# A change to a kernel

A Trainium2 kernel in raw Bass. Each change is traced through the code before it is run; then its result is given, and at the end why.

## The inputs

From the reference program:

~~~python
kernel_name = 'mk_vit_tower_d1_tok_img768_r4_a71a41'
~~~

The reference program's inputs, by name, type and shape:

~~~text
x: float32 [32, 3, 96, 96]
L0_tok_W: float32 [192, 768]
L0_tok_b: float32 [192]
L0_attn_ln1_w: float32 [192]
L0_attn_ln1_b: float32 [192]
L0_attn_ln2_w: float32 [192]
L0_attn_ln2_b: float32 [192]
L0_attn_decay: float32 [192]
L0_attn_first: float32 [192]
L0_attn_Wk_a: float32 [192, 192]
L0_attn_Wv_a: float32 [192, 192]
L0_attn_Wr_a: float32 [192, 192]
L0_attn_Wo_a: float32 [192, 192]
L0_attn_Wk_f: float32 [768, 192]
L0_attn_Wv_f: float32 [192, 768]
L0_attn_Wr_f: float32 [192, 192]
L0_ffn_norm1_w: float32 [192]
L0_ffn_norm1_b: float32 [192]
L0_ffn_qkv_w: float32 [576, 192]
L0_ffn_qkv_b: float32 [576]
L0_ffn_proj_w: float32 [192, 192]
L0_ffn_proj_b: float32 [192]
L0_ffn_norm2_w: float32 [192]
L0_ffn_norm2_b: float32 [192]
L0_ffn_w_gate: float32 [192, 8]
L0_ffn_W1: float32 [8, 192, 768]
L0_ffn_b1: float32 [8, 768]
L0_ffn_W2: float32 [8, 768, 192]
L0_ffn_b2: float32 [8, 192]
~~~

## The kernel

This version passes the check below. Parts that the changes do not touch are left out, as marked.

~~~python
from contextlib import ExitStack
import concourse.bass as bass
from concourse import mybir
F32 = mybir.dt.float32
I32 = mybir.dt.int32
U32 = mybir.dt.uint32
ALU = mybir.AluOpType
ACT = mybir.ActivationFunctionType
AX = mybir.AxisListType
B, NT, C = 32, 36, 192
TOK = B * NT
PD = 768
KP = PD // 128
G = 4
GI = B // G
GT = GI * NT
T = 96
GTILES = GT // T
TILES = TOK // T
C1 = C - 128
HID = 768
HB = HID // 128
NH, HD = 12, 16
HS = 3
NS = NH // HS
E = 8
MT = (2 * TOK + E * 127) // 128
# ... lines 28 to 47 left out
VAT = {name: 2 * i for i, name in enumerate(CHAN)}
# ... lines 49 to 59 stand in the diff
        for p in pairs[1:]:
            out.append([("score", p), ("value", p - 1)])
        out.append([("value", pairs[-1])])
        return out
    def back(g):
        return [[("proj", g), ("stats", "g", g)], [("apply", "g", g), ("turn", "g", g), ("logits", g)]]
    def weave(*lists):
        out, n = [], max(len(x) for x in lists)
        at = [0] * len(lists)
        for i in range(n):
            for k, x in enumerate(lists):
                while at[k] < (i + 1) * len(x) / n:
                    out += x[at[k]]
                    at[k] += 1
# ... lines 74 to 83 stand in the diff
    return s
WKV_PARTS = 7
def jobs_of(step):
    kind, x = step[0], step[-1]
    tiles = range(GTILES * x, GTILES * (x + 1))
    if kind == "tok":
        return [("tok", t) for t in tiles]
    if kind == "turn":
        return [("turn", step[1], x, b) for b in range(2)]
    if kind == "kvr":
# ... lines 94 to 101 stand in the diff
        return [("s", x), ("v", x)]
# ... lines 103 to 105 left out
        return [("proj", t) for t in tiles]
    if kind == "logits":
# ... lines 108 to 118 stand in the diff
    STEPS = schedule()
# ... lines 120 to 123 left out
    APPLIED = [s[1:] for s in STEPS if s[0] == "apply"]
    TURNED = [s[1:] for s in STEPS if s[0] == "turn"]
    assert LNS and len(set(JOBS)) == len(JOBS)
    ctx = ExitStack()
    with ctx:
        def sb(name, shape, dt=F32):
            return ctx.enter_context(nc.sbuf_tensor(name, shape, dt))
        def sem(name):
            return ctx.enter_context(nc.semaphore(name))
        ARENA = 2 * E * HID + E * HB * C
# ... lines 134 to 146 left out
        W2 = arena[:, 2 * E * HID:ARENA].rearrange("p (e n) -> p e n", e=E)
        patch = sb("patch", [128, G * KP * GT])
        XP = patch[:, :].rearrange("p (g k t) -> p g k t", g=G, k=KP)
        KE = [patch[:, i * GI * NH * NT:(i + 1) * GI * NH * NT] for i in range(2)]
        ffn = sb("ffn", [128, HB * GT + GTILES * C + 2 * HID])
        KF = ffn[:, 0:HB * GT].rearrange("p (m t) -> p m t", m=HB)
# ... lines 153 to 160 left out
        HTB = KVRW[:, :, :].rearrange("p b n -> p (b n)").rearrange("p (r b t) -> p r b t", r=2, b=2)
# ... lines 162 to 168 left out
        H = sb("h", [T, TILES, C])
        X = sb("x", [T, TILES, C])
        XH = sb("xh", [T, 2 * GTILES, C])
        HT = sb("ht", [128, 2, 2, GT])
        ST = sb("st", [T, TILES, 6])
        MV = sb("mv", [T, TILES, 2])
        VA = sb("va", [T, G, 2, GTILES])
        RS = sb("rs", [T, G, 2, GTILES])
        QT = sb("qt", [128, 2, 2, GT + 32])
        KT = sb("kt", [128, 2, 2, GT])
        HR = sb("hr", [128, 2, 2, 2 * HS * NT])
        VE = sb("ve", [108, 2, 2 * C])
        S = sb("s", [128, 2, NH * NT])
        MX = sb("mx", [128, 2, NH])
        SUM = sb("sum", [128, 2, NH])
        RI = sb("ri", [128, 2, NH])
        PT = sb("pt", [108, 2, 512])
        O = sb("o", [128, 2, C])
        OT = sb("ot", [128, 2, 2, GT])
        LG = sb("lg", [T, TILES, E])
# ... lines 189 to 194 left out
        patch_loaded = [sem(f"patch_loaded{g}") for g in range(G)]
# ... lines 196 to 201 left out
        wu_ready = sem("wu_ready")
# ... lines 203 to 248 stand in the diff
            eng.wait_ge(bank_full[b], n + 1)
# ... lines 250 to 256 stand in the diff
            a, n = CAT[name]
            return CO[0:rows, a:a + n]
# ... lines 259 to 264 stand in the diff
            def then(self, ins):
                self.n += 1
                ins.then_inc(self.s, 1)
            def settle(self):
                self.eng.wait_ge(self.s, self.n)
            def step(self, ins):
                self.then(ins)
                self.settle()
        def bc(ap, shape):
            return ap.to_broadcast(shape)
# ... lines 275 to 282 left out
        def group_tiles(g):
            return range(GTILES * g, GTILES * (g + 1))
# ... lines 285 to 289 left out
        NC2 = 2 * TILES
        ONEB = rcarve(NC2 * 128).rearrange("p (i b) -> p i b", b=128)
        RT = rcarve(NC2 * 2 * MT).rearrange("p (i a) -> p i a", a=2 * MT)
# ... lines 293 to 296 left out
        def qcarve(n, where="q"):
            whole = (QT if where == "q" else KT)[:, :, :, :].rearrange("p a b t -> p (a b t)")
            qat[where] += n
            assert qat[where] <= whole.shape[1]
            return whole[:, qat[where] - n:qat[where]]
# ... lines 302 to 309 left out
        def fcarve(n):
# ... lines 311 to 317 stand in the diff
        IG, IS, EJI = (fcarve(MT).bitcast(I32) for _ in range(3))
        HSB = [fcarve(HID) for _ in range(2)]
        HST = [fcarve(HID) for _ in range(2)]
        xh_dram = nc.dram_tensor("xh_scratch", [TOK, C], F32).ap()
        block = ctx.enter_context(nc.Block())
        @block.sync
        def _(sp):
            def load(name, dst, src):
                sp.dma_start(dst, src).then_inc(loaded[name], 16)
            load("tokw", TOKW, tokw)
            for g in range(G):
                sp.dma_start(XP[:, g], xp[:, g]).then_inc(patch_loaded[g], 16)
# ... lines 330 to 348 left out
            for n, (kind, g) in enumerate(APPLIED):
                if kind == "g":
# ... lines 351 to 357 stand in the diff
            sp.wait_ge(scattered, 16 * MT)
        @block.gpsimd
        def _(pool):
# ... lines 361 to 367 left out
            ch.settle()
# ... lines 369 to 375 stand in the diff
                    n = 2 if step[1] in "ab" else 1
                    pool.wait_ge(var_ready, nstat + 1)
                    src = VA[:, g, 0:n, :].rearrange("p a t -> p (a t)")
                    dst = RS[:, g, 0:n, :].rearrange("p a t -> p (a t)")
# ... lines 380 to 387 stand in the diff
                    pool.wait_ge(xb_ready, nxb + 1)
                    nxb += 1
# ... lines 390 to 415 stand in the diff
                        rows = 128 if b == 0 else C1
                        src = HTB[0:rows, gg % 2, b, 2 * NT * q:2 * NT * (q + 1)].rearrange("p (a t) -> p a t", a=2)
# ... lines 418 to 448 stand in the diff
        def _(act):
            ch = Chain(act, act_step)
# ... lines 451 to 457 stand in the diff
                if kind == "turn":
# ... lines 459 to 461 left out
                    for b in range(2):
                        rows = 128 if b == 0 else C1
                        job = ("turn", step[1], g, b)
                        ps = full(act, job)
# ... lines 466 to 474 stand in the diff
                        act.wait_ge(wu_ready, 1)
                    for w in range(3):
                        for b in range(2):
# ... lines 478 to 487 left out
                            elif w == 1:
                                ins = A(dst(V[c]), src, ACT.Identity)
# ... lines 490 to 498 stand in the diff
                        nexp += 1
                        if what == "p":
                            A(P3, P3, ACT.Exp).then_inc(exp_ready, 1)
                        elif what in ("e2f", "e2b"):
                            x = here(E2F if what == "e2f" else E2B)
                            A(x, x, ACT.Exp).then_inc(exp_ready, 1)
                        else:
# ... lines 506 to 520 stand in the diff
                        ps = full(act, ("rv", t))
                        A(TH[0:T, i, :], ps[0:T, 0:C], ACT.Tanh, scale=0.5).then_inc(th_ready, 1)
                if kind == "qk":
                    for n, dst in (("q", QT), ("k", KT)):
                        if n == "q" and g >= 2:
                            full(act, ("s", (g - 1) * GI // 2 - 1))
                        if n == "k" and g >= 2:
                            act.wait_ge(ke_ready, g - 1)
                        for b in range(2):
                            rows = 128 if b == 0 else C1
                            job = (n, g, b)
# ... lines 532 to 542 stand in the diff
                    job = ("pt", p)
                    ps = full(act, job)
# ... lines 545 to 552 stand in the diff
                    if q == 0 and gg >= 2:
                        full(act, ("proj", GTILES * (gg - 1) - 1))
                    for b in range(2):
                        rows = 128 if b == 0 else C1
# ... lines 557 to 580 stand in the diff
                for i in range(2):
# ... lines 582 to 595 stand in the diff
            TTR, TS, STT, CP, RED = dve.tensor_tensor, dve.tensor_scalar, dve.scalar_tensor_tensor, dve.tensor_copy, dve.tensor_reduce
# ... lines 597 to 603 left out
            dve.sem_inc(wu_ready, 1)
            dve.wait_ge(loaded["tokb"], 16)
            def tok(g):
                for t in group_tiles(g):
# ... lines 608 to 614 stand in the diff
                    ch.then(dve.bn_stats(ST[:, t, :], src[:, t, :]))
# ... lines 616 to 621 left out
                if kind in "ab":
# ... lines 623 to 625 left out
                    dve.sem_inc(var_ready, 1)
                else:
                    ins.then_inc(var_ready, 1)
            def apply(kind, g):
# ... lines 630 to 647 left out
                if kind in "ab":
# ... lines 649 to 651 left out
                    if kind == "b":
                        dve.sem_inc(xb_ready, 1)
# ... lines 654 to 658 left out
            def wkv(c, part):
# ... lines 660 to 662 left out
# ... lines 663 to 669 stand in the diff
# ... lines 670 to 701 left out
                if part == 6:
                    ch.step(STT(p[1], here(er), 1.0, p[0], ALU.add, ALU.mult))
                    ch.step(dve.reciprocal(p[0], p[1]))
                    TTR(dense(Z[c]), t1, p[0], ALU.mult).then_inc(z_ready, 1)
                    dve.wait_ge(z_ready, c + 1)
            def wo(g):
                for t in group_tiles(g):
# ... lines 709 to 716 stand in the diff
                    ps = full(dve, ("rv", t))
# ... lines 718 to 720 left out
# ... lines 721 to 730 stand in the diff
                ch.step(RED(MX[:, p % 2, :], ps, AX.X, ALU.max))
                if p >= 2:
# ... lines 733 to 756 stand in the diff
                for t in group_tiles(g):
# ... lines 758 to 769 stand in the diff
                for t in group_tiles(g):
                    ch.then(dve.max_index(TIX[:, t, :], TOP[:, t, :], LG[:, t, :]))
                ch.settle()
            for step in STEPS:
# ... lines 774 to 780 left out
                elif kind == "wkv":
# ... lines 782 to 789 stand in the diff
                    value(x)
# ... lines 791 to 798 left out
            dve.sem_inc(top_ready, 1)
# ... lines 800 to 826 left out
            ch.step(dve.tensor_tensor_scan(END[:, 0:E], const_("ones", T)[:, 0:E], TE8[:, 0:E], 0.0, ALU.mult, ALU.add))
# ... lines 828 to 834 stand in the diff
# ... lines 835 to 847 left out
            dve.sem_inc(table_ready, 1)
# ... lines 849 to 857 stand in the diff
# ... lines 858 to 860 left out
            dve.sem_inc(gm_ready, 1)
            dve.wait_ge(base_ready, G)
# ... lines 863 to 881 stand in the diff
                for i in range(2):
# ... lines 883 to 898 stand in the diff
            mm = pe.matmul
            def begin(job):
                b, n = PLACE[job]
                if n:
                    pe.wait_ge(bank_free[b], n)
                return banks[:, b, :]
            def end(ins, job):
                ins.then_inc(bank_full[PLACE[job][0]], 1)
# ... lines 907 to 923 left out
            for step in STEPS:
# ... lines 925 to 932 left out
                elif kind == "turn":
                    pe.wait_ge(xh_ready, APPLIED.index(step[1:]) + 1)
                    for b in range(2):
# ... lines 936 to 938 left out
                        for i in range(GTILES):
                            ins = pe.transpose(ps[0:rows, T * i:T * (i + 1)], XH[:, GTILES * (g % 2) + i, 128 * b:128 * b + rows], ident[0:T, 0:T])
# ... lines 941 to 947 stand in the diff
                            lo, n = C * w + 128 * b, 128 if b == 0 else C1
                            base = 0 if b == 0 else C1 * (g % 2)
                            end(over_channels(ps[base:base + n, 0:GT], h_(g, 0, GT), w_(KVRW, lo, lo + n), None), ("kvr", g, w, b))
                elif kind == "wo":
# ... lines 952 to 955 left out
                    for i, t in enumerate(group_tiles(g)):
                        ps = begin(("wo", t))
# ... lines 958 to 969 stand in the diff
                        over_channels(ps[0:T, 0:C], w_(RFW, 0, C), h_(g, T * i, T * (i + 1)), None)
                        if i == 0:
                            pe.wait_ge(kf_ready, HB * (nth + 1))
                        for m in range(HB):
                            ins = mm(ps[0:T, C:2 * C], KF[:, m, T * i:T * (i + 1)], VFW[:, m, :], start=(m == 0), stop=(m == HB - 1))
# ... lines 975 to 981 stand in the diff
                            rows = 128 if b == 0 else C1
                            lo = C * w + 128 * b
                            end(over_channels(ps[0:rows, 0:GT], h_(g, 0, GT, HTB), w_(QKVW, lo, lo + rows), None), (n, g, b))
# ... lines 985 to 991 stand in the diff
# ... lines 992 to 1002 left out
                elif kind == "value":
# ... lines 1004 to 1007 left out
                    for s in range(NS):
# ... lines 1009 to 1028 stand in the diff
                        o1 = OT[0:C1, g % 2, 1, T * i:T * (i + 1)]
# ... lines 1030 to 1036 stand in the diff
                    end(ins, ("lg", g))
# ... lines 1038 to 1040 left out
            end(mm(ps[0:T, T:2 * T], const_("ones", T), M12[:, :], start=True, stop=True), ("rank",))
# ... lines 1042 to 1101 stand in the diff
    n, kind, g = steps.index(step), step[1], step[2]
# ... lines 1103 to 1109 stand in the diff
    import numpy as np
# ... lines 1111 to 1142 left out
        "b2": np.tile(a["L0_ffn_b2"], (TILES, 1)),
# ... lines 1144 to 1153 left out
~~~

## The check

Each version is built for the chip and then run in the instruction-level simulator with its race detector on. The run must end, and the outputs must be finite and agree with the reference within bounds. A version can fail by a data race, a semaphore race, a deadlock, NaN or inf, wrong values, a read of memory that it has not written, or a refusal by the build. The simulator fills memory that was never written with NaN and refuses most reads of bytes that still belong to an earlier tile.

## Change 1, to the kernel above

~~~diff
--- before.py
+++ after.py
@@ -49,11 +49,13 @@
 def schedule():
     def front(g):
         return [("tok", g), ("stats", "a", g), ("apply", "a", g), ("turn", "a", g), ("kvr", g)]
-    def ffn(g):
-        return [[("wo", g), ("stats", "2", g)], [("apply", "2", g), ("turn", "2", g)], [("ff", g)],
-                [("stats", "b", g)]]
+    def ffn(g, h):
+        return [[("wo", g), ("stats", "2", g)], [("wo", h), ("stats", "2", h)],
+                [("apply", "2", g), ("turn", "2", g)], [("kf", g)],
+                [("apply", "2", h), ("turn", "2", h)], [("rv", g)], [("kf", h)], [("stats", "b", g)],
+                [("rv", h)], [("stats", "b", h)]]
     def keys(g):
-        return [[("apply", "b", g)], [("turn", "b", g), ("qk", g)]]
+        return [[("apply", "b", g)], [("turn", "b", g), ("qk", g)], [("spread", g)]]
     def attention(g):
         pairs = range(GI // 2 * g, GI // 2 * (g + 1))
         out = [[("score", pairs[0])]]
@@ -74,10 +76,11 @@
         return out
     def wkv(c):
         return [[("wkv", c, i)] for i in range(WKV_PARTS)]
-    s = front(0) + front(1)
-    s += weave(wkv(0), [[x] for x in front(2) + front(3)])
-    s += weave(wkv(1), ffn(0) + keys(0), ffn(1) + keys(1))
-    s += weave(ffn(2), ffn(3), attention(0) + back(0))
+    (tok0, *ln0, kvr0), (tok1, *ln1, kvr1), (tok2, *ln2, kvr2), (tok3, *ln3, kvr3) = (front(g) for g in range(G))
+    s = [tok0, tok1] + ln0 + [tok2] + ln1 + [kvr0, tok3, kvr1]
+    s += weave(wkv(0), [[x] for x in ln2 + ln3[:-1] + [kvr2, ln3[-1], kvr3]])
+    s += weave(wkv(1), ffn(0, 1) + keys(0) + keys(1))
+    s += weave(ffn(2, 3), attention(0) + back(0))
     s += weave(keys(2), attention(1) + back(1))
     s += weave(keys(3), attention(2) + back(2))
     s += weave(attention(3) + back(3))
@@ -94,8 +97,10 @@
         return [("kvr", x, w, b) for w in range(3) for b in range(2)]
     if kind == "wo":
         return [("wo", t) for t in tiles]
-    if kind == "ff":
-        return [("kf", x, m) for m in range(HB)] + [("rv", t) for t in tiles]
+    if kind == "kf":
+        return [("kf", x, m) for m in range(HB)]
+    if kind == "rv":
+        return [("rv", t) for t in tiles]
     if kind == "qk":
         return [(n, x, b) for n in ("q", "k") for b in range(2)]
     if kind == "score":
@@ -108,11 +113,15 @@
         return [("lg", x)]
     return []
 def moe_jobs():
-    out = [("rank",), ("gturn",)] + [("b2", t) for t in range(TILES)] + [("list",), ("xt", 0), ("h", 0, 0), ("h", 0, 1)]
+    out = [("rank",), ("gturn",), ("list",)] + [("b2", t) for t in range(TILES)]
+    out += [("xt", 0), ("xt", 1), ("h", 0, 0), ("h", 0, 1)]
     for j in range(MT):
+        out += [("ht", j, 0), ("ht", j, 1)]
         if j + 1 < MT:
-            out += [("xt", j + 1), ("h", j + 1, 0), ("h", j + 1, 1)]
-        out += [("ht", j, 0), ("ht", j, 1), ("y", j)]
+            out += [("h", j + 1, 0), ("h", j + 1, 1)]
+        if j + 2 < MT:
+            out.append(("xt", j + 2))
+        out.append(("y", j))
     return out
 def build(nc, xp, chan, const, tokw, tokb, kvrw, wow, kfw, rfw, vfw, qkvw, projw, projb, gatew,
           w1a, w1b, w2, b2, out):
@@ -203,46 +212,29 @@
         var_ready = sem("var_ready")
         rstd_ready = sem("rstd_ready")
         xh_ready = sem("xh_ready")
-        ht_ready = sem("ht_ready")
-        kvr_ready = sem("kvr_ready")
         diff_ready = sem("diff_ready")
         exp_ready = sem("exp_ready")
         z_ready = sem("z_ready")
-        x1_ready = sem("x1_ready")
         hx_ready = sem("hx_ready")
         kf_ready = sem("kf_ready")
         th_ready = sem("th_ready")
         h_ready = sem("h_ready")
         xb_ready = sem("xb_ready")
         xpb_ready = sem("xpb_ready")
-        qk_ready = sem("qk_ready")
         ke_ready = sem("ke_ready")
-        ve_ready = sem("ve_ready")
         hr_ready = sem("hr_ready")
-        sub_ready = sem("sub_ready")
         p_ready = sem("p_ready")
-        ri_ready = sem("ri_ready")
-        pt_ready = sem("pt_ready")
-        o_ready = sem("o_ready")
-        ot_ready = sem("ot_ready")
-        x2_ready = sem("x2_ready")
         base_ready = sem("base_ready")
         xh_stored = sem("xh_stored")
         top_ready = sem("top_ready")
         e2_ready = sem("e2_ready")
         mask_ready = sem("mask_ready")
         gf_ready = sem("gf_ready")
-        gft_ready = sem("gft_ready")
         gm_ready = sem("gm_ready")
         table_ready = sem("table_ready")
         index_ready = sem("index_ready")
-        out_ready = sem("out_ready")
         base_stored = sem("base_stored")
-        gathered = sem("gathered")
-        xt_ready = sem("xt_ready")
-        hs_ready = sem("hs_ready")
-        hst_ready = sem("hst_ready")
-        yg_ready = sem("yg_ready")
+        gathered = [sem(f"gathered{i}") for i in range(3)]
         scattered = sem("scattered")
         def full(eng, job):
             b, n = PLACE[job]
@@ -250,7 +242,7 @@
             return banks[:, b, :]
         def freed(ins, job):
             ins.then_inc(bank_free[PLACE[job][0]], 1)
-        def after_freed(eng, job):
+        def taken(eng, job):
             b, n = PLACE[job]
             eng.wait_ge(bank_free[b], n + 1)
         def const_(name, rows=128):
@@ -259,6 +251,9 @@
         def chan_(name, b, lo=0, hi=None):
             a = VAT[name] + b
             return CH[lo:(128 if b == 0 else C1) if hi is None else hi, a:a + 1]
+        def turned_(eng, kind, g):
+            for b in range(2):
+                taken(eng, ("turn", kind, g, b))
         class Chain:
             def __init__(self, eng, s):
                 self.eng, self.s, self.n = eng, s, 0
@@ -311,7 +306,8 @@
             fat[0] += n
             assert fat[0] <= ffn.shape[1]
             return ffn[:, fat[0] - n:fat[0]]
-        XG, YG = ([qcarve(C, "k") for _ in range(2)] for _ in range(2))
+        XG = [qcarve(C, "k") for _ in range(3)]
+        YG = [S[:, i, 0:C] for i in range(2)]
         XT = [fcarve(256).rearrange("p (b t) -> p b t", b=2) for _ in range(2)]
         LST = fcarve(2 * MT)
         LT2 = fcarve(2 * MT).rearrange("p (a j) -> p a j", a=2)
@@ -351,7 +347,9 @@
                     sp.wait_ge(xh_ready, n + 1)
                     sp.dma_start(xh_dram[GT * g:GT * (g + 1), :].rearrange("(t p) c -> p t c", p=T),
                                  XH[:, GTILES * (g % 2):GTILES * (g % 2 + 1), :]).then_inc(xh_stored, 16)
-            sp.wait_ge(out_ready, TILES + 1)
+            sp.wait_ge(gm_ready, 1)
+            for t in range(TILES):
+                taken(sp, ("b2", t))
             sp.dma_start(out[0:TOK, :].rearrange("(t p) c -> p t c", p=T), H[:, :, :]).then_inc(base_stored, 16)
             sp.dma_start(out[TOK:TOK + 128, :], O[:, 0, :]).then_inc(base_stored, 16)
             sp.wait_ge(base_stored, 32)
@@ -369,7 +367,7 @@
             pool.sem_inc(cleared, 1)
             pool.wait_ge(loaded["const"], 16)
             pool.wait_ge(loaded["projb"], 16)
-            nstat = nx1 = nxb = nqk = nx2 = 0
+            nstat = nxb = 0
             for step in STEPS:
                 kind, g = step[0], step[-1]
                 if kind == "stats":
@@ -380,8 +378,8 @@
                     pool.tensor_tensor(dst, src, const_("power", T)[:, 0:n * GTILES], ALU.pow).then_inc(rstd_ready, 1)
                     nstat += 1
                 if kind == "stats" and step[1] == "2":
-                    pool.wait_ge(x1_ready, nx1 + 1)
-                    nx1 += 1
+                    for t in group_tiles(g):
+                        taken(pool, ("wo", t))
                     sl = slice(GTILES * g, GTILES * (g + 1))
                     pool.tensor_tensor(H[:, sl, :], H[:, sl, :], X[:, sl, :], ALU.add).then_inc(hx_ready, 1)
                 if kind == "apply" and step[1] == "b":
@@ -390,26 +388,9 @@
                     sl = slice(GTILES * g, GTILES * (g + 1))
                     pool.tensor_tensor(X[:, sl, :], X[:, sl, :], bc(PROJB[:, :].unsqueeze(1), [T, GTILES, C]),
                                        ALU.add).then_inc(xpb_ready, 1)
-                if kind == "qk":
-                    pool.wait_ge(qk_ready, 2 * (nqk + 1))
-                    nqk += 1
-                    if g == 0:
-                        full(pool, ("tok", TILES - 1))
-                    if g >= 2:
-                        full(pool, ("s", (g - 1) * GI // 2 - 1))
-                    for b, heads in ((0, 8), (1, 4)):
-                        rows = 128 if b == 0 else C1
-                        at_ = 0 if b == 0 else GI * 8 * NT
-                        ke = KE[g % 2][0:rows, at_:at_ + GI * heads * NT].rearrange("p (i h t) -> p i h t", i=GI, h=heads)
-                        src = KT[0:rows, g % 2, b, :].rearrange("p (i t) -> p i t", i=GI)
-                        for h in range(heads):
-                            m = const_(f"head{b}", rows)[:, h:h + 1]
-                            ch.then(pool.tensor_scalar(ke[:, :, h, :], src, m, None, ALU.mult))
-                    ch.settle()
-                    pool.sem_inc(ke_ready, 1)
                 if kind == "score":
                     gg, q = divmod(g, GI // 2)
-                    pool.wait_ge(ht_ready, 2 * (TURNED.index(("b", gg)) + 1))
+                    turned_(pool, "b", gg)
                     if g >= 2:
                         full(pool, ("v", g - 2))
                     for b in range(2):
@@ -418,31 +399,30 @@
                         dst = HR[0:rows, g % 2, b, :].rearrange("p (a s t) -> p a s t", a=2, s=HS)
                         pool.tensor_copy(dst, bc(src.unsqueeze(2), [rows, 2, HS, NT])).then_inc(hr_ready, 1)
                 if kind == "stats" and step[1] == "g":
-                    pool.wait_ge(x2_ready, nx2 + 1)
-                    nx2 += 1
+                    for t in group_tiles(g):
+                        taken(pool, ("proj", t))
                     sl = slice(GTILES * g, GTILES * (g + 1))
                     pool.tensor_tensor(H[:, sl, :], H[:, sl, :], X[:, sl, :], ALU.add).then_inc(base_ready, 1)
             pool.wait_ge(index_ready, 1)
             pool.wait_ge(xh_stored, 16 * G)
             def gather(j):
-                if j >= 2:
-                    full(pool, ("xt", j - 2))
-                pool.indirect_dma_start(XG[j % 2], None, xh_dram[:, :],
-                                        bass.IndirectOffsetOnAxis(ap=IG[:, j:j + 1], axis=0)).then_inc(gathered, 16)
-                pool.wait_ge(gathered, 16 * (j + 1))
+                if j >= 3:
+                    full(pool, ("xt", j - 3))
+                pool.indirect_dma_start(XG[j % 3], None, xh_dram[:, :],
+                                        bass.IndirectOffsetOnAxis(ap=IG[:, j:j + 1], axis=0)).then_inc(gathered[j % 3], 16)
             def scatter(j):
-                pool.wait_ge(yg_ready, j + 1)
+                taken(pool, ("y", j))
                 if j == 0:
                     pool.wait_ge(base_stored, 32)
                 else:
                     pool.wait_ge(scattered, 16 * j)
                 pool.indirect_dma_start(out[:, :], bass.IndirectOffsetOnAxis(ap=IS[:, j:j + 1], axis=0),
                                         YG[j % 2], None, compute_op=ALU.add).then_inc(scattered, 16)
-            gather(0)
-            gather(1)
+            for j in range(3):
+                gather(j)
             for j in range(MT):
-                if j + 2 < MT:
-                    gather(j + 2)
+                if j + 3 < MT:
+                    gather(j + 3)
                 scatter(j)
             pool.wait_ge(scattered, 16 * MT)
         @block.scalar
@@ -451,7 +431,7 @@
             A = act.activation
             act.wait_ge(loaded["chan"], 16)
             act.wait_ge(cleared, 1)
-            nturn = nexp = 0
+            nexp = 0
             affine = {"a": ("ln1_w", "ln1_b"), "2": ("ln2_w", "ln2_b"), "b": ("n1_w", "n1_b"), "g": ("n2_w", "n2_b")}
             for step in STEPS:
                 kind, g = step[0], step[-1]
@@ -466,9 +446,6 @@
                         ht = HTB if step[1] == "b" else HT
                         ins = A(ht[0:rows, g % 2, b, :], ps[0:rows, 0:GT], ACT.Identity, bias=chan_(b_, b), scale=chan_(w, b))
                         freed(ins, job)
-                        after_freed(act, job)
-                        act.sem_inc(ht_ready, 1)
-                    nturn += 1
                 if kind == "kvr":
                     c, half = divmod(g, 2)
                     if g == 0:
@@ -490,9 +467,6 @@
                             else:
                                 ins = A(dst(ER[c]), src, ACT.Exp, scale=-1.0)
                             freed(ins, job)
-                            after_freed(act, job)
-                    ch.settle()
-                    act.sem_inc(kvr_ready, 1)
                 if kind == "wkv" and step[2] in EXPS:
                     for what in EXPS[step[2]]:
                         act.wait_ge(diff_ready, nexp + 1)
@@ -506,15 +480,17 @@
                             x = here(E1F if what == "e1f" else E1B)
                             ch.step(A(x[:, 0:CI, :], x[:, 0:CI, :], ACT.Exp, bias=WU[:, 0:1]))
                             A(x[:, CI:IC, :], x[:, CI:IC, :], ACT.Exp, bias=WU[:, 1:2]).then_inc(exp_ready, 1)
-                if kind == "ff":
+                if kind == "kf":
                     if ffs(STEPS, g):
                         full(act, ("rv", GTILES * ffs(STEPS, g)[0] + GTILES - 1))
-                    for m in range(HB):
-                        job = ("kf", g, m)
-                        ps = full(act, job)
-                        freed(A(KF[:, m, :], ps[:, 0:GT], ACT.Relu), job)
-                        after_freed(act, job)
-                        A(KF[:, m, :], KF[:, m, :], ACT.Square).then_inc(kf_ready, 1)
+                    for m in range(HB + 1):
+                        if m < HB:
+                            ps = full(act, ("kf", g, m))
+                            freed(A(KF[:, m, :], ps[:, 0:GT], ACT.Relu), ("kf", g, m))
+                        if m:
+                            taken(act, ("kf", g, m - 1))
+                            A(KF[:, m - 1, :], KF[:, m - 1, :], ACT.Square).then_inc(kf_ready, 1)
+                if kind == "rv":
                     if ffs(STEPS, g):
                         act.wait_ge(h_ready, ffs(STEPS, g)[1])
                     for i, t in enumerate(group_tiles(g)):
@@ -532,11 +508,9 @@
                             ps = full(act, job)
                             ins = A(dst[0:rows, g % 2, b, 0:GT], ps[0:rows, 0:GT], ACT.Identity, bias=chan_(n + "_b", b))
                             freed(ins, job)
-                            after_freed(act, job)
-                        act.sem_inc(qk_ready, 1)
                 if kind == "score":
                     p = step[1]
-                    act.wait_ge(sub_ready, p + 1)
+                    taken(act, ("s", p))
                     A(S[:, p % 2, :], S[:, p % 2, :], ACT.Exp, scale=HD ** -0.5).then_inc(p_ready, 1)
                 if kind == "value":
                     p = step[1]
@@ -545,8 +519,6 @@
                     if p >= 2:
                         full(act, ("pv", p - 2))
                     freed(A(PT[:, p % 2, :], ps[0:108, :], ACT.Copy), job)
-                    after_freed(act, job)
-                    act.sem_inc(pt_ready, 1)
                     job = ("ot", p)
                     ps = full(act, job)
                     gg, q = divmod(p, GI // 2)
@@ -557,24 +529,18 @@
                         src = ps[0:rows, 128 * b:128 * b + 128].rearrange("p (a q) -> p a q", a=2)[:, :, 0:NT]
                         dst = OT[0:rows, gg % 2, b, 2 * NT * q:2 * NT * (q + 1)].rearrange("p (a q) -> p a q", a=2)
                         ins = A(dst, src, ACT.Identity, bias=chan_("v_b", b))
-                        if b == 0:
-                            ch.step(ins)
-                        else:
+                        if b == 1:
                             freed(ins, job)
-                    after_freed(act, job)
-                    act.sem_inc(ot_ready, 1)
             act.wait_ge(top_ready, 1)
             A(DD[:, 0:TILES], DD[:, 0:TILES], ACT.Exp).then_inc(e2_ready, 1)
-            act.wait_ge(out_ready, TILES + 1)
+            act.wait_ge(gm_ready, 1)
             def turned(j):
                 job = ("xt", j)
                 ps = full(act, job)
                 if j >= 2:
                     full(act, ("h", j - 2, 1))
-                ch.step(A(XT[j % 2][:, 0, :], ps[:, 0:128], ACT.Identity, bias=chan_("n2_b", 0), scale=chan_("n2_w", 0)))
+                A(XT[j % 2][:, 0, :], ps[:, 0:128], ACT.Identity, bias=chan_("n2_b", 0), scale=chan_("n2_w", 0))
                 freed(A(XT[j % 2][0:C1, 1, :], ps[0:C1, 128:256], ACT.Identity, bias=chan_("n2_b", 1), scale=chan_("n2_w", 1)), job)
-                after_freed(act, job)
-                act.sem_inc(xt_ready, 1)
             def gelu(j):
                 if j >= 2:
                     full(act, ("ht", j - 2, 1))
@@ -582,14 +548,13 @@
                     job = ("h", j, i)
                     ps = full(act, job)
                     freed(A(HSB[j % 2][:, 384 * i:384 * (i + 1)], ps[:, 0:384], ACT.Gelu), job)
-                    after_freed(act, job)
-                    act.sem_inc(hs_ready, 1)
             turned(0)
+            turned(1)
             gelu(0)
-            for j in range(MT):
+            for j in range(1, MT):
+                gelu(j)
                 if j + 1 < MT:
                     turned(j + 1)
-                    gelu(j + 1)
         @block.vector
         def _(dve):
             ch = Chain(dve, dve_step)
@@ -608,7 +573,7 @@
                     ps = full(dve, ("tok", t))
                     freed(TTR(H[:, t, :], ps[0:T, 0:C], TOKB[:, :], ALU.add), ("tok", t))
                 for t in group_tiles(g):
-                    after_freed(dve, ("tok", t))
+                    taken(dve, ("tok", t))
             def stats(kind, g):
                 src = H if kind in "ab" else X
                 for t in group_tiles(g):
@@ -663,7 +628,10 @@
                 t1, t2 = dense(MF[:, 0:WN]), dense(MB[:, 0:WN])
                 rev = slice(None, None, -1)
                 if part == 0:
-                    dve.wait_ge(kvr_ready, 2 * (c + 1))
+                    for g in (2 * c, 2 * c + 1):
+                        for w in range(3):
+                            for b in range(2):
+                                taken(dve, ("kvr", g, w, b))
                     ch.then(dve.tensor_tensor_scan(MF[:, 0:WL], W[:, 0:WL], k[:, 0:WL], FAR, ALU.add, ALU.max))
                     ch.step(dve.tensor_tensor_scan(MB[:, 0:WL][:, rev], W[:, 0:WL][:, rev], k[:, 0:WL][:, rev], FAR, ALU.add, ALU.max))
                 if part == 1:
@@ -709,8 +677,7 @@
                     ps = full(dve, ("wo", t))
                     freed(TTR(X[:, t, :], ps[0:T, 0:C], X[:, t, :], ALU.add), ("wo", t))
                 for t in group_tiles(g):
-                    after_freed(dve, ("wo", t))
-                dve.sem_inc(x1_ready, 1)
+                    taken(dve, ("wo", t))
             nth, nff, nproj = [0], [0], [0]
             def ff(g):
                 for i, t in enumerate(group_tiles(g)):
@@ -721,10 +688,25 @@
                 nff[0] += 1
                 dve.wait_ge(hx_ready, nff[0])
                 for i, t in enumerate(group_tiles(g)):
-                    after_freed(dve, ("rv", t))
+                    taken(dve, ("rv", t))
                     ch.then(STT(H[:, t, :], TH[0:T, i, :], 0.5, H[:, t, :], ALU.mult, ALU.add))
                 ch.settle()
                 dve.sem_inc(h_ready, 1)
+            def spread(g):
+                if g == 0:
+                    full(dve, ("tok", TILES - 1))
+                if g >= 2:
+                    full(dve, ("s", (g - 1) * GI // 2 - 1))
+                for b, heads in ((0, 8), (1, 4)):
+                    taken(dve, ("k", g, b))
+                    rows = 128 if b == 0 else C1
+                    at_ = 0 if b == 0 else GI * 8 * NT
+                    ke = KE[g % 2][0:rows, at_:at_ + GI * heads * NT].rearrange("p (i h t) -> p i h t", i=GI, h=heads)
+                    src = KT[0:rows, g % 2, b, :].rearrange("p (i t) -> p i t", i=GI)
+                    for h in range(heads):
+                        ins = TS(ke[:, :, h, :], src, const_(f"head{b}", rows)[:, h:h + 1], None, ALU.mult)
+                        if (b, h) == (1, 3):
+                            ins.then_inc(ke_ready, 1)
             def score(p):
                 ps = full(dve, ("s", p))[:, 0:NH * NT].rearrange("p (h k) -> p h k", h=NH)
                 e = S[:, p % 2, :].rearrange("p (h k) -> p h k", h=NH)
@@ -733,24 +715,22 @@
                     full(dve, ("pt", p - 2))
                     full(dve, ("pv", p - 2))
                 freed(TTR(e, ps, bc(MX[:, p % 2, :].unsqueeze(2), [128, NH, NT]), ALU.subtract), ("s", p))
-                after_freed(dve, ("s", p))
-                dve.sem_inc(sub_ready, 1)
                 pv = full(dve, ("v", p))[0:108, 0:2 * C].rearrange("p (a c) -> p a c", a=2)
                 freed(TTR(VE[:, p % 2, :].rearrange("p (a c) -> p a c", a=2), pv,
                           bc(const_("slab", 108).unsqueeze(1), [108, 2, C]), ALU.mult), ("v", p))
-                after_freed(dve, ("v", p))
-                dve.sem_inc(ve_ready, 1)
+            def value(p):
+                e = S[:, p % 2, :].rearrange("p (h k) -> p h k", h=NH)
                 dve.wait_ge(p_ready, p + 1)
                 ch.step(RED(SUM[:, p % 2, :], e, AX.X, ALU.add))
                 ch.step(dve.reciprocal(RI[:, p % 2, :], SUM[:, p % 2, :]))
-            def value(p):
-                ps = full(dve, ("pv", p))[:, 0:C].rearrange("p (h d) -> p h d", h=NH)
+                ps = full(dve, ("pv", p))
                 if p >= 2:
                     full(dve, ("ot", p - 2))
-                freed(TTR(O[:, p % 2, :].rearrange("p (h d) -> p h d", h=NH), ps,
-                          bc(RI[:, p % 2, :].unsqueeze(2), [128, NH, HD]), ALU.mult), ("pv", p))
-                after_freed(dve, ("pv", p))
-                dve.sem_inc(o_ready, 1)
+                for a in range(2):
+                    r = slice(64 * a, 64 * a + 64)
+                    ins = TTR(O[r, p % 2, :].rearrange("p (h d) -> p h d", h=NH), ps[r, C * a:C * (a + 1)].rearrange("p (h d) -> p h d", h=NH),
+                              bc(RI[r, p % 2, :].unsqueeze(2), [64, NH, HD]), ALU.mult)
+                freed(ins, ("pv", p))
             def proj(g):
                 nproj[0] += 1
                 dve.wait_ge(xpb_ready, projs(STEPS, g))
@@ -758,12 +738,11 @@
                     ps = full(dve, ("proj", t))
                     freed(TTR(X[:, t, :], ps[0:T, 0:C], X[:, t, :], ALU.add), ("proj", t))
                 for t in group_tiles(g):
-                    after_freed(dve, ("proj", t))
-                dve.sem_inc(x2_ready, 1)
+                    taken(dve, ("proj", t))
             def logits(g):
                 ps = full(dve, ("lg", g))[0:T, 0:GTILES * E].rearrange("p (t e) -> p t e", e=E)
                 freed(CP(LG[:, GTILES * g:GTILES * (g + 1), :], ps), ("lg", g))
-                after_freed(dve, ("lg", g))
+                taken(dve, ("lg", g))
                 for t in group_tiles(g):
                     ch.then(dve.max(TOP[:, t, :], LG[:, t, :]))
                 ch.settle()
@@ -782,8 +761,10 @@
                     wkv(step[1], step[2])
                 elif kind == "wo":
                     wo(x)
-                elif kind == "ff":
+                elif kind == "rv":
                     ff(x)
+                elif kind == "spread":
+                    spread(x)
                 elif kind == "score":
                     score(x)
                 elif kind == "value":
@@ -828,7 +809,7 @@
             ch.step(TTR(BASE[:, 0:E], END[:, 0:E], TE8[:, 0:E], ALU.subtract))
             ch.step(TS(BASE[:, 0:E], BASE[:, 0:E], 128.0, None, ALU.mult))
             freed(TTR(sf, ps[0:T, 0:T].rearrange("p (t e) -> p t e", e=E), et(TOTC[:, :]).rearrange("p e t -> p t e"), ALU.add), ("rank",))
-            after_freed(dve, ("rank",))
+            taken(dve, ("rank",))
             ch.step(TTR(sf, sf, bc(BASE[:, 0:E].unsqueeze(1), [T, TILES, E]), ALU.add))
             for c, m in enumerate((m1, m2)):
                 ch.step(TTR(tmp, m, sf, ALU.mult))
@@ -849,9 +830,19 @@
             ch.step(TTR(EJC[:, :, :], bc(iota[:, 0:MT].unsqueeze(2), [T, MT, E]), bc(END[:, 0:E].unsqueeze(1), [T, MT, E]), ALU.is_ge))
             ch.step(RED(EJ[:, :], EJC[:, :, :], AX.X, ALU.add))
             ch.step(TS(EJI[0:T, :], EJ[:, :], float(E - 1), None, ALU.min))
+            ps = full(dve, ("list",))
+            freed(CP(LST[:, :], ps[:, 0:2 * MT]), ("list",))
+            taken(dve, ("list",))
+            ch.then(TS(LT2[:, 0, :], LST[:, 0:MT], -1.0, 0.0, ALU.add, ALU.max))
+            ch.then(TS(LT2[:, 1, :], LST[:, 0:MT], 0.0, const_("spare"), ALU.is_equal, ALU.mult))
+            ch.settle()
+            ch.then(CP(IG[:, :], LT2[:, 0, :]))
+            ch.then(STT(IS[:, :], LST[:, 0:MT], -1.0, LT2[:, 1, :], ALU.add, ALU.add))
+            ch.settle()
+            dve.sem_inc(index_ready, 1)
             ps = full(dve, ("gturn",))
             freed(CP(GFT[:, :], ps[0:T, 0:T]), ("gturn",))
-            after_freed(dve, ("gturn",))
+            taken(dve, ("gturn",))
             for t in range(TILES):
                 ch.then(TS(GM[:, t, :], GFT[:, :], const_("tile", T)[:, t:t + 1], None, ALU.mult))
             ch.then(dve.memset(O[:, 0, :], 0.0))
@@ -863,19 +854,6 @@
             for t in range(TILES):
                 ps = full(dve, ("b2", t))
                 freed(TTR(H[:, t, :], ps[0:T, 0:C], H[:, t, :], ALU.add), ("b2", t))
-                after_freed(dve, ("b2", t))
-                dve.sem_inc(out_ready, 1)
-            dve.sem_inc(out_ready, 1)
-            ps = full(dve, ("list",))
-            freed(CP(LST[:, :], ps[:, 0:2 * MT]), ("list",))
-            after_freed(dve, ("list",))
-            ch.then(TS(LT2[:, 0, :], LST[:, 0:MT], -1.0, 0.0, ALU.add, ALU.max))
-            ch.then(TS(LT2[:, 1, :], LST[:, 0:MT], 0.0, const_("spare"), ALU.is_equal, ALU.mult))
-            ch.settle()
-            ch.then(CP(IG[:, :], LT2[:, 0, :]))
-            ch.then(STT(IS[:, :], LST[:, 0:MT], -1.0, LT2[:, 1, :], ALU.add, ALU.add))
-            ch.settle()
-            dve.sem_inc(index_ready, 1)
             def hst(j):
                 if j >= 2:
                     full(dve, ("y", j - 2))
@@ -883,16 +861,12 @@
                     job = ("ht", j, i)
                     ps = full(dve, job)
                     freed(CP(HST[j % 2][:, 384 * i:384 * (i + 1)], ps[:, 0:384]), job)
-                    after_freed(dve, job)
-                    dve.sem_inc(hst_ready, 1)
             for j in range(MT):
                 hst(j)
                 if j >= 2:
                     dve.wait_ge(scattered, 16 * (j - 1))
                 ps = full(dve, ("y", j))
                 freed(TS(YG[j % 2], ps[:, 0:C], LST[:, MT + j:MT + j + 1], None, ALU.mult), ("y", j))
-                after_freed(dve, ("y", j))
-                dve.sem_inc(yg_ready, 1)
         @block.tensor
         def _(pe):
             ident = const_("ident")
@@ -941,7 +915,7 @@
                         end(ins, job)
                 elif kind == "kvr":
                     need("kvrw")
-                    pe.wait_ge(ht_ready, 2 * (TURNED.index(("a", g)) + 1))
+                    turned_(pe, "a", g)
                     for w in range(3):
                         for b in range(2):
                             ps = begin(("kvr", g, w, b))
@@ -958,12 +932,13 @@
                         z0 = Z[c][:, GT * half + T * i:GT * half + T * (i + 1)]
                         z1 = Z[c][base:base + C1, CI * NT + T * i:CI * NT + T * (i + 1)]
                         end(over_channels(ps[0:T, 0:C], w_(WOW, 0, C, base), (z0, z1), None), ("wo", t))
-                elif kind == "ff":
+                elif kind == "kf":
                     need("kfw", "rfw", "vfw")
-                    pe.wait_ge(ht_ready, 2 * (TURNED.index(("2", g)) + 1))
+                    turned_(pe, "2", g)
                     for m in range(HB):
                         ps = begin(("kf", g, m))
                         end(over_channels(ps[:, 0:GT], h_(g, 0, GT), w_(KFW, 128 * m, 128 * (m + 1)), None), ("kf", g, m))
+                elif kind == "rv":
                     nth = ffs(STEPS, g)[1] if ffs(STEPS, g) else 0
                     for i, t in enumerate(group_tiles(g)):
                         ps = begin(("rv", t))
@@ -975,7 +950,7 @@
                         end(ins, ("rv", t))
                 elif kind == "qk":
                     need("qkvw")
-                    pe.wait_ge(ht_ready, 2 * (TURNED.index(("b", g)) + 1))
+                    turned_(pe, "b", g)
                     for w, n in enumerate("qk"):
                         for b in range(2):
                             ps = begin((n, g, b))
@@ -985,7 +960,9 @@
                 elif kind == "score":
                     p = g
                     gg, q = divmod(p, GI // 2)
-                    pe.wait_ge(ke_ready, qks(STEPS, gg))
+                    pe.wait_ge(ke_ready, gg + 1)
+                    for b in range(2):
+                        taken(pe, ("q", gg, b))
                     ps = begin(("s", p))
                     for a in range(2):
                         i = 2 * q + a
@@ -1009,20 +986,22 @@
                         ins = pe.transpose(ps[0:108, 128 * s:128 * (s + 1)], S[:, p % 2, 108 * s:108 * (s + 1)], ident)
                     end(ins, ("pt", p))
                     ps = begin(("pv", p))
-                    pe.wait_ge(pt_ready, p + 1)
-                    pe.wait_ge(ve_ready, p + 1)
-                    for a in range(2):
-                        for s in range(NS):
-                            ins = mm(ps[64 * a:64 * a + 64, 48 * s:48 * (s + 1)], PT[:, p % 2, 128 * s + 64 * a:128 * s + 64 * a + 64],
-                                     VE[:, p % 2, C * a + 48 * s:C * a + 48 * (s + 1)], start=True, stop=True)
+                    taken(pe, ("pt", p))
+                    taken(pe, ("v", p))
+                    ve = VE[:, p % 2, :].rearrange("p (a c) -> p a c", a=2)
+                    po = ps[:, 0:2 * C].rearrange("p (a c) -> p a c", a=2)
+                    for s in range(NS):
+                        ins = mm(po[:, :, 48 * s:48 * (s + 1)], PT[:, p % 2, 128 * s:128 * (s + 1)],
+                                 ve[:, :, 48 * s:48 * (s + 1)], start=True, stop=True)
                     end(ins, ("pv", p))
-                    pe.wait_ge(o_ready, p + 1)
+                    taken(pe, ("pv", p))
                     ps = begin(("ot", p))
                     pe.transpose(ps[:, 0:128], O[:, p % 2, 0:128], ident)
                     end(pe.transpose(ps[0:C1, 128:256], O[:, p % 2, 128:C], ident), ("ot", p))
                 elif kind == "proj":
                     need("projw")
-                    pe.wait_ge(ot_ready, GI // 2 * (g + 1))
+                    for p in range(GI // 2 * g, GI // 2 * (g + 1)):
+                        taken(pe, ("ot", p))
                     for i, t in enumerate(group_tiles(g)):
                         ps = begin(("proj", t))
                         o0 = OT[:, g % 2, 0, T * i:T * (i + 1)]
@@ -1030,7 +1009,7 @@
                         end(over_channels(ps[0:T, 0:C], w_(PROJW, 0, C), (o0, o1), None), ("proj", t))
                 elif kind == "logits":
                     need("gatew")
-                    pe.wait_ge(ht_ready, 2 * (TURNED.index(("g", g)) + 1))
+                    turned_(pe, "g", g)
                     ps = begin(("lg", g))
                     for i in range(GTILES):
                         ins = over_channels(ps[0:T, E * i:E * (i + 1)], w_(GATEW, 0, E), h_(g, T * i, T * (i + 1)), None)
@@ -1042,60 +1021,62 @@
             pe.wait_ge(gf_ready, 1)
             ps = begin(("gturn",))
             end(pe.transpose(ps[0:T, 0:T], GF[:, :], ident[0:T, 0:T]), ("gturn",))
+            pe.wait_ge(table_ready, 1)
+            ps = begin(("list",))
+            for i in range(NC2):
+                ins = mm(ps[:, 0:2 * MT], ONEB[:, i, :], RT[:, i, :], start=(i == 0), stop=(i == NC2 - 1))
+            end(ins, ("list",))
             pe.wait_ge(gm_ready, 1)
             need("b2")
             for t in range(TILES):
                 ps = begin(("b2", t))
                 end(mm(ps[0:T, 0:C], GM[:, t, :], B2[:, :], start=True, stop=True), ("b2", t))
-            pe.wait_ge(table_ready, 1)
-            ps = begin(("list",))
-            for i in range(NC2):
-                ins = mm(ps[:, 0:2 * MT], ONEB[:, i, :], RT[:, i, :], start=(i == 0), stop=(i == NC2 - 1))
-            end(ins, ("list",))
             need("w1a", "w1b", "w2")
-            def up(j, e):
-                pe.wait_ge(gathered, 16 * (j + 1))
+            def turn_tokens(j):
+                pe.wait_ge(gathered[j % 3], 16 * (j // 3 + 1))
                 ps = begin(("xt", j))
-                pe.transpose(ps[:, 0:128], XG[j % 2][:, 0:128], ident)
-                end(pe.transpose(ps[0:C1, 128:256], XG[j % 2][:, 128:C], ident), ("xt", j))
-                pe.wait_ge(xt_ready, j + 1)
+                pe.transpose(ps[:, 0:128], XG[j % 3][:, 0:128], ident)
+                end(pe.transpose(ps[0:C1, 128:256], XG[j % 3][:, 128:C], ident), ("xt", j))
+            def up(j):
+                e = expert[j] = pe.value_load(EJI[0:1, j:j + 1], min_val=0, max_val=E - 1)
+                taken(pe, ("xt", j))
                 for i in range(2):
                     ps = begin(("h", j, i))
                     mm(ps[:, 0:384], XT[j % 2][:, 0, :], W1A[:, bass.ds(e, 1), 384 * i:384 * (i + 1)], start=True, stop=False)
                     end(mm(ps[:, 0:384], XT[j % 2][0:C1 + 1, 1, :], W1B[0:C1 + 1, bass.ds(e, 1), 384 * i:384 * (i + 1)],
                            start=False, stop=True), ("h", j, i))
-            def down(j, e):
+            def turn_hidden(j):
                 for i in range(2):
-                    pe.wait_ge(hs_ready, 2 * j + i + 1)
+                    taken(pe, ("h", j, i))
                     ps = begin(("ht", j, i))
                     for k in range(3):
                         at_ = 384 * i + 128 * k
                         ins = pe.transpose(ps[:, 128 * k:128 * (k + 1)], HSB[j % 2][:, at_:at_ + 128], ident)
                     end(ins, ("ht", j, i))
+            def down(j):
                 ps = begin(("y", j))
                 for k in range(HB):
                     if k % 3 == 0:
-                        pe.wait_ge(hst_ready, 2 * j + k // 3 + 1)
-                    ins = mm(ps[:, 0:C], HST[j % 2][:, 128 * k:128 * (k + 1)], W2[:, bass.ds(e, 1), C * k:C * (k + 1)],
+                        taken(pe, ("ht", j, k // 3))
+                    ins = mm(ps[:, 0:C], HST[j % 2][:, 128 * k:128 * (k + 1)], W2[:, bass.ds(expert[j], 1), C * k:C * (k + 1)],
                              start=(k == 0), stop=(k == HB - 1))
                 end(ins, ("y", j))
-            def expert(j):
-                return pe.value_load(EJI[0:1, j:j + 1], min_val=0, max_val=E - 1)
-            e_next = expert(0)
-            up(0, e_next)
+            expert = {}
+            turn_tokens(0)
+            turn_tokens(1)
+            up(0)
             for j in range(MT):
-                e_now = e_next
+                turn_hidden(j)
                 if j + 1 < MT:
-                    e_next = expert(j + 1)
-                    up(j + 1, e_next)
-                down(j, e_now)
+                    up(j + 1)
+                if j + 2 < MT:
+                    turn_tokens(j + 2)
+                down(j)
 EXPS = {1: ("e1f", "e2f", "e1b", "e2b"), 2: ("p",)}
 def ffs(steps, g):
-    order = [s[-1] for s in steps if s[0] == "ff"]
+    order = [s[-1] for s in steps if s[0] == "rv"]
     n = order.index(g)
     return (order[n - 1], n) if n else None
-def qks(steps, g):
-    return [s[-1] for s in steps if s[0] == "qk"].index(g) + 1
 def projs(steps, g):
     return [s[-1] for s in steps if s[0] == "apply" and s[1] == "b"].index(g) + 1
 def ht_readers(steps, step):
@@ -1103,7 +1084,7 @@
     if kind == "b":
         return [("v", (g - 1) * GI // 2 - 1)] if g >= 2 else [("kvr", G - 1, 2, 1)]
     for s in reversed(steps[:n]):
-        if s[0] in ("kvr", "ff", "logits") and s[-1] % 2 == g % 2:
+        if s[0] in ("kvr", "rv", "logits") and s[-1] % 2 == g % 2:
             return [jobs_of(s)[-1]]
     return []
 def kernel(**inputs):
~~~

### Trace

1. The hunks, in order.
- schedule: `ffn(g, h)` pairs two groups, `ff` splits into `kf` and `rv`, `spread` is new, and the front steps are reordered.
- jobs_of, moe_jobs: new PSUM job order, with `list` before `b2` and `xt` two ahead.
- semaphores: many `*_ready` are dropped for `taken` on `bank_free`; `gathered` becomes three.
- carving: XG gets three slots in KT, YG moves into S.
- sync: the base store waits `gm_ready` and every `b2`.
- pool: the KE fill leaves; x1 and x2 waits become `taken`; gathers run three ahead.
- scalar: settles go, Relu and Square are staggered, and the MoE order changes.
- vector: `spread`, SUM/RI in `value`, two half writes of O, list before gturn.
- tensor: `pv` is four wide matmuls; the MoE loop is reordered.
- helpers: `ffs` keys on `rv`, `qks` goes, `ht_readers` names `rv`.

2. Can `taken` be met by the wrong increment? `begin` waits `bank_free[b] >= n`, `full` waits `bank_full[b] >= n + 1`, and `freed` makes bank_free n+1. The next job on b cannot be filled before n+1 is reached, so increments on one bank are serial. A `taken` wait of n+1 therefore proves this job's consumer finished.

3. HT reuse under the new order. Front: a0 to slot 0, a1 to slot 1, then kvr0 and kvr1; a2 to slot 0 waits for kvr0. a3 comes after kvr2 and uses slot 1, last read by kvr1. In `weave(ffn(2, 3), attention(0) + back(0))` the lists have 10 and 7 entries. At i=5 rv(2) is emitted; at i=7 (5.6) the second list reaches proj 0; at i=8 (6.3) it reaches apply/turn/logits of g0, after rv(3). So turn(g,0) on slot 0 finds rv(2), which follows kf(2) on the PE. The question whether a turn falls between kf and rv of its parity closes. In the next weave, turn(g,1) finds rv(3).

4. KF. Steps run kf(0), kf-side turn for 1, rv(0), kf(1), rv(1). kf(1) on scalar waits `full(rv, 2)`, the last rv tile of group 0, so KF is free. Within kf, Relu m is issued, then `taken(kf, m-1)`, then Square m-1; at m=HB=6 only Square 5 remains. That makes six kf_ready increments, and rv(1) waits 12. TH waits h_ready 1 before reuse. `hx_ready` arrives in the order of stats 2 (0,1,2,3), which is also the order of rv. No cycle: scalar finishes all squares before its rv step.

5. KE on vector. spread(0) waits `full(tok, 11)`, so patch is no longer read. spread(2) waits s(3), spread(3) waits s(7), the last pairs of groups 0 and 1. Both score jobs precede in STEPS. It reads KT after `taken(k, g, b)`. Only the twelfth TS increments ke_ready; the Trainium skill states that VectorE's queue is strict FIFO, and the last completion stands for the eleven before it. The old count on KT reuse, `ke_ready >= g - 1`, gives 1 for g=2, meaning spread(0) ended. Score waits gg+1; spread(1) precedes attention(0), spread(2) precedes attention(2). QT is now covered by `taken(pe, ("q", gg, b))`, with K implied by the spread.

6. pv. For s=0..3, stationary PT is [108,128] and moving is [108,2,48], so output is [128,2,48] at columns 48s and 192+48s. The widest column is 383, within 512. All four starts write disjoint columns with no accumulation. PT columns 128s..128s+127 are all copied (4·128=512). Vector takes rows 0..63 from columns 0..191 and rows 64..127 from 192..383: the matching a. Off-diagonal products are ignored. Operands start at partition 0 or 64 alike.

7. Does moving SUM/RI leave S or O open? value(p) waits p_ready p+1, steps both, then writes O after `full(ot, p-2)`. score(p+2) overwrites S later in vector order, after the stepped RED and after `full(pt, p)` and `full(pv, p)`. VE slot p is reused after the same pv wait. Transposes of O on the PE follow `taken(pv, p)`, whose increment sits on the second half; the first half is earlier in the same FIFO.

8. Removed scalar settles: OT b=0 then b=1 with `freed`, XT likewise, kvr with `freed` per job. ScalarE is strict FIFO too, and readers use `taken` on the last. Vector part 0 waits all twelve kvr jobs of its half. HTB readers are unchanged, and pool now waits both turn jobs.

9. MoE order. Jobs: rank, gturn, list, b2, xt0, xt1, h0, then ht j, h j+1, xt j+2, y j. PE issues turn_hidden(j), up(j+1), turn_tokens(j+2), down(j): equal. Last: j=24 has only ht and y. Scalar: turned 0, turned 1, gelu 0, gelu 1, turned 2, and so on, equal to h1, xt2. Vector consumes list before gturn, but PE places gturn first, needs no list result for it, and list is issued right after table_ready, which vector raised beforehand. The distinct banks of adjacent jobs come from PLACE, which is left out; nothing printed contradicts them.

10. XG and gathers. Gather j+3 waits `full(xt, j)`, and PE waits `gathered[j%3] >= 16*(j//3+1)`: j=0 16, j=3 16·2, j=24 16·9. One DMA per semaphore is in flight, as the skill's DMA page demands. The share of XG and YG in KT falls from 768 to 576 floats of 1152. Gathers into KT start after index_ready, behind every spread on vector. Pool's gather(j+3) needs xt j, which PE issues before y j-2, so no cycle with scatter.

11. YG in S: 192 of 432 columns per slot. Vector's first write follows the last `full(pv, 15)`, and PE's transposes of S precede that; Exp was awaited by p_ready. Reuse at j=2 waits scattered 16, the end of scatter 0. Scatters remain serial. Base store waits all b2 and gm_ready before reading H and O; the first scatter waits base_stored 32.

12. Scalar now starts XT after gm_ready rather than after b2. The ones row of XT and the settle of O's memset lie in omitted lines near gm_ready, and PE has itself waited gm_ready. EJI is written before gm_ready as well, so value_load is ordered.

13. Forecast: no printed line yields a race, cycle or wrong value. The riskiest new access is the PE's read of KE written by vector with one increment on the last of twelve instructions; `ins.then_inc(ke_ready, 1)` with `pe.wait_ge(ke_ready, gg + 1)` and strict FIFO closes it. A pass is expected, with residual risk in unseen XH waits and carving.

Verdict before the run: it passes the check (chance of passing: 82 in 100).

### Result

The version passed the check.

## Why change 1 passed

A near version failed with a semaphore race:

~~~text
SemaphoreRace: PE (I-3779) waits for semaphore $167 gathered >= 16, which can be met by Pool (I-270) (incremented it to 16) and also by Pool (I-276) (incremented it to 48): on hardware the wait may pass after either.
~~~

From that version to this one:

~~~diff
--- before.py
+++ after.py
@@ -235,5 +235,5 @@
         index_ready = sem("index_ready")
         base_stored = sem("base_stored")
-        gathered = sem("gathered")
+        gathered = [sem(f"gathered{i}") for i in range(3)]
         scattered = sem("scattered")
         def full(eng, job):
@@ -410,5 +410,5 @@
                     full(pool, ("xt", j - 3))
                 pool.indirect_dma_start(XG[j % 3], None, xh_dram[:, :],
-                                        bass.IndirectOffsetOnAxis(ap=IG[:, j:j + 1], axis=0)).then_inc(gathered, 16)
+                                        bass.IndirectOffsetOnAxis(ap=IG[:, j:j + 1], axis=0)).then_inc(gathered[j % 3], 16)
             def scatter(j):
                 taken(pool, ("y", j))
@@ -1034,5 +1034,5 @@
             need("w1a", "w1b", "w2")
             def turn_tokens(j):
-                pe.wait_ge(gathered, 16 * (j + 1))
+                pe.wait_ge(gathered[j % 3], 16 * (j // 3 + 1))
                 ps = begin(("xt", j))
                 pe.transpose(ps[:, 0:128], XG[j % 3][:, 0:128], ident)
~~~

Three gathers are now issued back to back: `for j in range(3): gather(j)`, and the old `pool.wait_ge(gathered, 16 * (j + 1))` inside `gather` is gone. That wait kept one DMA at a time on the single semaphore in the earlier kernel.

The near version kept one `gathered` with three DMAs in flight. PE's wait for 16, meant for gather 0, could be met by Pool I-270 or by I-276, whose increment reached 48. These are likely gathers 0 and 2.

The rule comes from the message and from the Trainium skill's DMA page. A DMA's 16 is made of separate engine completions, so two DMAs in flight that share a semaphore can fill each other's count before the first has landed. The page asks for one semaphore per in-flight slot.

The line that holds is `.then_inc(gathered[j % 3], 16)`, paired with `pe.wait_ge(gathered[j % 3], 16 * (j // 3 + 1))`. From the fourth on, gather j reuses the semaphore of gather j-3 only after `full(pool, ("xt", j - 3))` inside its call. PE fills that `xt` bank only after its own wait on the same semaphore, so each semaphore carries one DMA at a time. The last gather, 24, uses slot 0, and PE waits for 144 on its semaphore. A wrong read on a chip under the near version was not run.

The trace in hindsight. The forecast was right. Step 10 decided it: it computed the waits (16, 32, and 16·9 for gather 24) and closed the shared-semaphore risk with "One DMA per semaphore is in flight". Step 13 named the KE read as riskiest; the near run shows the gathers were the place that had actually broken.

Step 9 left bank placement to the omitted PLACE, and step 12 leaned on omitted lines around `gm_ready`. The pass settles both doubts for the simulator only, including the vector engine taking `list` before `gturn` while PE fills them in the other order.

To carry over. When a change lets several DMAs fly where each was waited for before, check that each in-flight slot that is waited for on its own has its own semaphore, and that a slot's next DMA is ordered after the wait on its previous count or after the increments which that wait counts.
